# A change to a kernel

A Trainium2 kernel in raw Bass. Each change is traced through the code before it is run; then its result is given, and at the end why.

## The inputs

From the reference program:

~~~python
kernel_name = 'mk_lm_tower_d2_tok_ids256_r4_9b1fdd'
~~~

The reference program's inputs, by name, type and shape:

~~~text
x: int32 [1, 2048]
L0_tok_ple_table: float32 [32000, 512]
L0_attn_ln_gamma: float32 [64]
L0_attn_ln_beta: float32 [64]
L0_attn_in_proj_w: float32 [256, 64]
L0_attn_conv_w: float32 [128, 1, 4]
L0_attn_conv_b: float32 [128]
L0_attn_x_proj_w: float32 [36, 128]
L0_attn_dt_proj_w: float32 [128, 4]
L0_attn_dt_proj_b: float32 [128]
L0_attn_A_log: float32 [128, 16]
L0_attn_D: float32 [128]
L0_attn_out_proj_w: float32 [64, 128]
L0_attn_gate_w: float32 [64, 64]
L0_attn_gate_b: float32 [64]
L0_ffn_w1s: float32 [255, 64]
L0_ffn_b1s: float32 [255]
L0_ffn_w2s: float32 [255, 64, 64]
L0_ffn_b2s: float32 [255, 64]
L1_attn_Wq: float32 [64, 512]
L1_attn_bq: float32 [512]
L1_attn_Wk: float32 [64, 512]
L1_attn_bk: float32 [512]
L1_attn_Wv: float32 [64, 512]
L1_attn_bv: float32 [512]
L1_attn_Wu: float32 [512, 64]
L1_attn_bu: float32 [64]
L1_ffn_gate_w: float32 [64, 16]
L1_ffn_gate_b: float32 [16]
L1_ffn_w1: float32 [16, 64, 128]
L1_ffn_b1: float32 [16, 128]
L1_ffn_w2: float32 [16, 128, 64]
L1_ffn_b2: float32 [16, 64]
L1_ffn_gamma: float32 [64]
L1_ffn_beta: float32 [64]
~~~

## The kernel

This version passes the check below. Parts that the changes do not touch are left out, as marked.

~~~python
from contextlib import ExitStack
import concourse.bass as bass
from concourse import mybir
F32 = mybir.dt.float32
BF16 = mybir.dt.bfloat16
I32 = mybir.dt.int32
U32 = mybir.dt.uint32
ALU = mybir.AluOpType
ACT = mybir.ActivationFunctionType
AX_X = mybir.AxisListType.X
P = 128
SEED = 1
BANK = 512
NEG = -1.0e30
class Steps:
    def __init__(self, eng, sem):
        self.eng, self.sem, self.n = eng, sem, 0
    def did(self, ins):
        ins.then_inc(self.sem, 1)
        self.n += 1
        return self.n
    def after(self, n=None):
        self.eng.wait_ge(self.sem, self.n if n is None else n)
def tower_kernel(nc, a, out):
    T = a["x"].shape[1]
    V, HID = a["L0_tok_ple_table"].shape
    E = a["L0_attn_gate_w"].shape[0]
    LAYER = 3
    NT = T // P
    NCH = T // BANK
    TPC = BANK // P
    DI = a["L0_attn_D"].shape[0]
    DS = a["L0_attn_A_log"].shape[1]
    KC = a["L0_attn_conv_w"].shape[2]
    RK = a["L0_attn_dt_proj_w"].shape[1]
    NH = a["L1_attn_Wq"].shape[1] // E
    NP = NH // 2
    NE = a["L1_ffn_gate_w"].shape[1]
    FF = a["L1_ffn_w1"].shape[2]
    ND = a["L0_ffn_w1s"].shape[0]
    NDP = ND + 1
    DL = NDP.bit_length() - 1
    NG = NDP // 32
    EPS = 1e-5
    with ExitStack() as ctx:
        def sb(name, shape, dt=F32):
            return ctx.enter_context(nc.sbuf_tensor(name, shape, dt))
        def sem(name):
            return ctx.enter_context(nc.semaphore(name))
        ps = ctx.enter_context(nc.psum_tensor("ps", [P, 8, BANK], F32))
        arena = sb("arena", [P, 26 * 1024])
        taken = {"mamba": 0, "tree": 0, "attention": 0, "moe": 0}
        def part(stage, shape, dt=F32):
            n = 1
            for d in shape[1:]:
                n *= d
            words = n * mybir.dt.size(dt) // 4
            v = arena[0:shape[0], taken[stage]:taken[stage] + words]
            taken[stage] += words
            if dt != F32:
                v = v.bitcast(dt)
            if len(shape) == 2:
                return v
            names = "abcd"[:len(shape) - 1]
            return v.rearrange(f"p ({' '.join(names)}) -> p {' '.join(names)}", **dict(zip(names[1:], shape[2:])))
        ident = sb("ident", [P, P])
# ... lines 67 to 69 left out
        mask_k = sb("mask_k", [P, P], BF16)
        sel = sb("sel", [96, 32, P], BF16)
        iota_e = sb("iota_e", [P, NE])
        h0 = sb("h0", [P, NT, E])
        h1 = sb("h1", [P, NT, E])
        h3 = sb("h3", [P, NT, E])
        cen = sb("cen", [P, NT, E])
        sq = sb("sq", [P, NT, E])
        xn = sb("xn", [P, NT, E])
        stat = sb("stat", [P, 8, NT])
        xt = sb("xt", [P, T])
# ... lines 81 to 83 left out
        rows = sb("rows", [P, NT], U32)
# ... lines 85 to 117 left out
        dA = part("mamba", [DI, 2, BANK])
# ... lines 119 to 134 left out
        s_const = sem("constants_ready")
# ... lines 136 to 164 left out
        s_scan = sem("scan_done")
        s_dbu = sem("dbu_done")
        s_hc = sem("hc_ready")
        s_yac = sem("hc_accumulated")
        s_y = sem("y_gated")
        s_op = sem("out_projected")
        s_mo = sem("gated_out")
        s_mt = sem("out_turned")
        s_h1 = sem("h1_ready")
        w1n = part("tree", [P, 2, E])
        w1T = part("tree", [P, NDP])
        b2n = part("tree", [P, 2, E])
        w2n = part("tree", [P, NDP // 2, E])
        sel2 = part("tree", [96, 16, 2, E], BF16)
        ls = part("tree", [P, NT, DL])
        pw = part("tree", [P, NT, DL])
        pmT = part("tree", [P, 2, T])
        zz = part("tree", [P, 4, BANK])
        bcg = part("tree", [96, 2, T], BF16)
        tw0 = taken["tree"]
        sc = part("tree", [P, NT, NDP])
        taken["tree"] = tw0
        parts = part("tree", [P, 2, 3, T], BF16)
        taken["tree"] = tw0 + NT * NDP
        mk = part("tree", [P, NT, NDP])
        taken["tree"] = tw0 + 2 * 3 * T // 2
        rem = part("tree", [P, T])
        s_tpad = sem("tree_pads_zeroed")
        s_wt = sem("tree_weights_loaded")
        s_w2n = sem("tree_w2_loaded")
# ... lines 195 to 197 left out
        s_sce = sem("tree_scores_in_sbuf")
        s_ls = sem("tree_path_scores")
        s_pw = sem("tree_path_weights")
        s_pm = sem("tree_node_weights")
        s_pmp = sem("tree_node_weights_turned")
        s_pmT = sem("tree_node_weights_in_sbuf")
        s_parts = sem("tree_parts")
        s_bg = sem("tree_group_loaded_even")
        s_bg1 = sem("tree_group_loaded_odd")
        s_zb = sem("tree_weight_broadcast")
        s_z = sem("tree_z_ready")
        s_zu = sem("tree_z_used")
        s_sum = sem("tree_summed")
        s_h2 = sem("h2_ready")
        s_xr = sem("xt_pads_restored")
        wqk = sb("wqk", [P, 2, NH * E])
        wv = sb("wv", [P, NH * E])
        wu = sb("wu", [E + 1, NH, E + 1])
# ... lines 216 to 226 left out
        on = sb("on", [P, TPC, E])
# ... lines 228 to 231 left out
        s_ke = sem("kv_in_sbuf")
# ... lines 233 to 236 left out
        s_mr = sem("row_max_in_q")
        s_st = sem("scores_turned")
        s_ex = sem("exp_done")
        s_av = sem("av_step")
        s_ot = sem("av_in_sbuf")
        s_pj = sem("head_projected")
# ... lines 243 to 269 left out
        s_hg = sem("expert_gated")
        s_m2 = sem("expert_down")
        s_mm = sem("moe_summed")
        s_yt = sem("moe_in_sbuf")
        s_ytp = sem("moe_turned")
        s_ya = sem("moe_added")
        s_fin = sem("result_ready")
        s_out = sem("result_stored")
        UNITS = [(h, ic) for ic in range(NCH) for h in range(2)]
        NSTEP = sum(4 * (ic + 1) for _, ic in UNITS)
        FIRST = [sum(4 * (ic + 1) for _, ic in UNITS[:n]) for n in range(len(UNITS) + 1)]
        block = ctx.enter_context(nc.Block())
        @block.sync
        def _(sp):
            def load(dst, src, s):
                sp.dma_start(dst, src).then_inc(s, 16)
            load(ids[:, :], a["x"].rearrange("b (c p) -> (b c) p", p=P), s_ids)
            col = lambda ap: ap.rearrange("(p o) -> p o", o=1)
# ... lines 288 to 296 left out
                (gam[:, :], col(a[m + "ln_gamma"])), (bet[:, :], col(a[m + "ln_beta"])),
            ):
                load(dst, src, s_wm)
            sp.wait_ge(s_wpad, 1)
            row = lambda ap: ap.rearrange("(o n) -> o n", o=1)
            m = "L1_attn_"
            for dst, src in (
# ... lines 304 to 318 left out
            ):
                load(dst, src, s_we)
            sp.wait_ge(s_tpad, 1)
            m = "L0_ffn_"
            for dst, src in (
                (w1n[:, 0, :], a[m + "w1s"][0:P, :]), (w1n[0:ND - P, 1, :], a[m + "w1s"][P:ND, :]),
                (w1T[E:E + 1, 0:ND], row(a[m + "b1s"])),
                (b2n[:, 0, :], a[m + "b2s"][0:P, :]), (b2n[0:ND - P, 1, :], a[m + "b2s"][P:ND, :]),
            ):
                load(dst, src, s_wt)
            pairs = a[m + "w2s"][0:ND - 1].rearrange("(q h) d o -> h d q o", h=2)
            for q0 in range(0, NDP // 2, 32):
                q1 = min(q0 + 32, ND // 2)
                for h in range(2):
                    load(w2n[h * E:(h + 1) * E, q0:q1, :], pairs[h, :, q0:q1, :], s_w2n)
            load(w2n[0:E, ND // 2, :], a[m + "w2s"][ND - 1], s_w2n)
            sp.wait_ge(s_parts, 2)
            for g in range(NG):
                if g >= 2:
                    sp.wait_ge(s_zu, (g - 1) * 16 * NCH + SEED)
                r = 32 * (g % 4)
                for k in range(3):
                    load(bcg[32 * k:32 * k + 32, g % 2, :], parts[r:r + 32, g // 4, k, :], (s_bg, s_bg1)[g % 2])
            sp.wait_ge(s_fin, 1)
            sp.dma_start(out.rearrange("b (c p) d -> p (b c) d", p=P), xn[:, :, :]).then_inc(s_out, 16)
            sp.wait_ge(s_out, 16)
        N_WM, N_WA, N_WE, N_WT, N_W2 = 13 * 16, 8 * 16, 8 * 16, 5 * 16, 9 * 16
        @block.gpsimd
        def _(pool):
            st = Steps(pool, step_g)
            st.did(pool.memset(ident[:, :], 0.0))
            st.after()
            pool.affine_select(out=ident[:, :], in_=ident[:, :], compare_op=ALU.not_equal, fill=1.0,
                               base=0, pattern=[[-1, P]], channel_multiplier=1).then_inc(s_ident, 1)
            pool.wait_ge(s_ident, 1)
            for t in (wqk[E:P], wv[E:P], gw[E:P], w1[E:P], b2[:, :]):
# ... lines 355 to 372 left out
                    in_=a["L0_tok_ple_table"].rearrange("v (k e) -> (v k) e", e=E),
                    in_offset=bass.IndirectOffsetOnAxis(ap=rows[:, c:c + 1], axis=0),
                ).then_inc(s_emb, 16)
            for t, fill in ((identb, 1.0), (nident, -1.0)):
                st.did(pool.affine_select(out=t[:, :], in_=t[:, :], compare_op=ALU.not_equal, fill=fill,
                                          base=0, pattern=[[-1, P]], channel_multiplier=1))
            st.did(pool.affine_select(out=mask_q[:, :], in_=mask_q[:, :], compare_op=ALU.is_gt, fill=NEG,
# ... lines 380 to 387 left out
            st.after()
            pool.sem_inc(s_const, 1)
            pool.wait_ge(s_h1, 2 * NCH + SEED)
            for t in (w1T[:, :], b2n[:, :, :], w1n[:, 1, :], w2n[E:P, ND // 2, :]):
                st.did(pool.memset(t, 0.0))
                st.after()
            pool.sem_inc(s_tpad, 1)
            st.did(pool.memset(sel2[:, :, :, :], 0.0))
            for part in range(3):
                st.after()
                st.did(pool.affine_select(out=sel2[:, :, :, :], in_=sel2[:, :, :, :], compare_op=ALU.not_equal,
                                          fill=1.0, base=-32 * part, pattern=[[-2, 16], [-1, 2], [0, E]],
                                          channel_multiplier=1))
            st.after()
            pool.sem_inc(s_tpad, 1)
            pool.wait_ge(s_h2, 1)
            st.did(pool.memset(qa[E:P, :, :], 0.0))
            st.did(pool.memset(ka[E:P, :, :], 0.0))
# ... lines 406 to 409 left out
            pool.wait_ge(s_apad, 1)
            pool.wait_ge(s_wa, N_WA)
            with pool.Fori(0, NP) as p:
                pool.wait_ge(s_hd, p * len(UNITS) + SEED)
                pool.tensor_copy(wpair[:, :, :], wqk[:, :, bass.ds(p * P, P)]).then_inc(s_qs, 1)
                pool.tensor_copy(wupair[:, :, :], wu[:, bass.ds(p * 2, 2), :]).then_inc(s_qs, 1)
        @block.tensor
        def _(pe):
            for s in (s_yac, s_op, s_mt, s_av, s_pj, s_zu, s_m2, s_ytp):
                pe.sem_inc(s, SEED)
            def turn_tokens(k):
                pe.wait_ge(s_xn, k + 1)
                for c in range(NT):
                    last = pe.transpose(ps[0:E, c // TPC, (c % TPC) * P:(c % TPC + 1) * P], xn[:, c, :], ident[:, :])
                    if c % TPC == TPC - 1:
                        last.then_inc(s_xtp, 1)
            pe.wait_ge(s_ident, 1)
            pe.wait_ge(s_idr, 1)
            pe.transpose(ps[:, 7, 0:NT], idr[:, :], ident[0:NT, 0:NT]).then_inc(s_idt, 1)
            pe.wait_ge(s_wm, N_WM)
            pe.wait_ge(s_wtap, 1)
            for k in range(2):
# ... lines 432 to 466 left out
            with pe.Fori(0, NCH) as c:
# ... lines 468 to 487 left out
                for r in range(TPC):
                    last = pe.matmul(ps[:, 6, r * E:(r + 1) * E], mo[:, r * P:(r + 1) * P], ident[0:E, 0:E],
                                     start=True, stop=True)
                last.then_inc(s_mt, 1)
            turn_tokens(1)
            pe.wait_ge(s_wt, N_WT)
            for k in range(2):
                m = pe.transpose(ps[0:E, 7, k * P:(k + 1) * P], w1n[:, k, :], ident[:, :])
# ... lines 496 to 498 left out
            for c in range(NT):
                pe.matmul(ps[:, (4 + c // 2) % 8, (c % 2) * NDP:(c % 2) * NDP + ND], xt[:, c * P:(c + 1) * P],
                          w1T[:, 0:ND], start=True, stop=True).then_inc(s_sc, 1)
            pe.wait_ge(s_sce, NT // 2)
            pe.wait_ge(s_pm, 1)
            for k in range(2):
                for c in range(NT):
                    m = pe.transpose(ps[:, 4 * k + c // TPC, (c % TPC) * P:(c % TPC + 1) * P],
                                     sc[:, c, k * P:(k + 1) * P], ident[:, :])
                    if c % TPC == TPC - 1:
                        m.then_inc(s_pmp, 1)
            pe.wait_ge(s_pmT, 8)
            for c in range(NT):
                pe.matmul(ps[:, 4 + c // 8, (c % 8) * E:(c % 8 + 1) * E], pmT[:, 0, c * P:(c + 1) * P],
                          b2n[:, 0, :], start=(c % 8 == 0), stop=False)
            pe.wait_ge(s_w2n, N_W2)
            pe.wait_ge(s_tpad, 2)
            NU = 16 * NCH
            with pe.Fori(0, NG // 2) as g2:
                for gi in range(2):
                    pe.wait_ge((s_bg, s_bg1)[gi], g2 * 48 + 48)
                    for v in range(NU + 2):
                        if v < NU:
                            q, c = divmod(v, NCH)
                            pe.wait_ge(s_z, (g2 * 2 * NU + gi * NU + v - 3 if gi or v >= 4 else g2 * 2 * NU) + SEED)
                            pe.matmul(ps[:, v % 4, :], sel2[:, q, :, :].rearrange("p h e -> p (h e)"),
                                      bcg[:, gi, c * BANK:(c + 1) * BANK], start=True, stop=True).then_inc(s_zb, 1)
                        if v >= 2:
                            q, c = divmod(v - 2, NCH)
                            pe.wait_ge(s_z, g2 * 2 * NU + gi * NU + v - 1 + SEED)
                            for r in range(TPC):
                                i = c * TPC + r
                                m = pe.matmul(ps[:, 4 + i // 8, (i % 8) * E:(i % 8 + 1) * E],
                                              zz[:, (v - 2) % 4, r * P:(r + 1) * P],
                                              w2n[:, bass.ds(g2 * 32 + (gi * 16 + q), 1), :].rearrange("p o e -> p (o e)"),
                                              start=False, stop=False)
                            m.then_inc(s_zu, 1)
            for c in range(NT):
                m = pe.matmul(ps[:, 4 + c // 8, (c % 8) * E:(c % 8 + 1) * E], pmT[:, 1, c * P:(c + 1) * P],
                              b2n[:, 1, :], start=False, stop=(c % 8 == 7))
            m.then_inc(s_sum, 1)
            turn_tokens(2)
            pe.wait_ge(s_xt, 3 * NCH)
            pe.wait_ge(s_xr, 1)
            pe.wait_ge(s_wa, N_WA)
            def scores_max(p, n, k):
                h, ic = UNITS[n]
                g = FIRST[n] + k
                r, jc = divmod(k, ic + 1)
                w = BANK if jc < ic else (r + 1) * P
                q0 = ic * BANK + r * P
                pe.wait_ge(s_mxd, (p * NSTEP + g - 1 if g >= 2 else p * NSTEP) + SEED)
                m = pe.matmul(ps[:, g % 2, 0:w], qa[:, h, q0:q0 + P], ka[:, h, jc * BANK:jc * BANK + w],
                              start=True, stop=jc < ic)
                if jc == ic:
                    m = pe.matmul(ps[:, g % 2, r * P:(r + 1) * P], identb[:, :], mask_q[:, :], start=False, stop=True)
                m.then_inc(s_sm, 1)
            def scores_turned(p, n, k):
                h, ic = UNITS[n]
                g = FIRST[n] + k
                lo = max(0, k - 4 * ic) * P
                bank = 2 + g % 4
                pe.wait_ge(s_ex, (p * NSTEP + g - 3 if g >= 4 else p * NSTEP) + SEED)
                m = pe.matmul(ps[:, bank, lo:BANK], ka[:, h, k * P:(k + 1) * P],
                              qa[:, h, ic * BANK + lo:(ic + 1) * BANK], start=True, stop=k < 4 * ic)
                if k >= 4 * ic:
                    m = pe.matmul(ps[:, bank, lo:lo + P], identb[:, :], mask_k[:, :], start=False, stop=True)
                m.then_inc(s_st, 1)
            def values(p, n, k):
                h, ic = UNITS[n]
                g = FIRST[n] + k
                lo = max(0, k - 4 * ic) * P
                if k == 0:
                    pe.wait_ge(s_ot, p * len(UNITS) + n + SEED)
                pe.wait_ge(s_ex, p * NSTEP + g + 1 + SEED)
                m = pe.matmul(ps[0:E + 1, 6, lo:BANK], va[:, k, h, :], pt[:, g % 4, lo:BANK],
                              start=(k == 0), stop=(k == 4 * ic + 3))
                m.then_inc(s_av, 1)
            def project(p, n):
                pe.wait_ge(s_ot, p * len(UNITS) + n + 1 + SEED)
                pe.wait_ge(s_hd, p * len(UNITS) + n + SEED)
                for r in range(TPC):
                    m = pe.matmul(ps[:, 7, r * (E + 1):(r + 1) * (E + 1)], ot[:, r * P:(r + 1) * P],
                                  wupair[:, UNITS[n][0], :], start=True, stop=True)
                m.then_inc(s_pj, 1)
# ... lines 584 to 633 left out
            with pe.Fori(0, NCH) as c:
                for e in range(NE + 1):
# ... lines 636 to 641 left out
                    if e == 0:
                        pe.wait_ge(s_yt, c + SEED)
                        pe.matmul(ps[0:E, 4, :], b2[:, :], gT[:, bass.ds(c * BANK, BANK)], start=True, stop=False)
                    else:
                        pe.wait_ge(s_hg, c * NE + e + SEED)
                        pe.matmul(ps[0:E, 4, :], w2[:, e - 1, :], hg[:, (e - 1) % 2, :],
                                  start=False, stop=(e == NE)).then_inc(s_m2, 1)
                pe.wait_ge(s_yt, c + 1 + SEED)
                pe.wait_ge(s_ya, c + SEED)
                for r in range(TPC):
                    m = pe.matmul(ps[:, 5, r * E:(r + 1) * E], yt[:, r * P:(r + 1) * P], ident[0:E, 0:E],
                                  start=True, stop=True)
                m.then_inc(s_ytp, 1)
        @block.scalar
        def _(act):
            for s in (s_ex, s_ot, s_yt):
                act.sem_inc(s, SEED)
            def ln_std(k):
                act.wait_ge(s_var, k + 1)
                act.activation(stat[:, 3, :], stat[:, 2, :], ACT.Sqrt).then_inc(s_std, 1)
            def turned(k):
                for c in range(NCH):
                    act.wait_ge(s_xtp, k * NCH + c + 1)
                    act.activation(xt[0:E, c * BANK:(c + 1) * BANK], ps[0:E, c, :], ACT.Copy).then_inc(s_xt, 1)
            act.wait_ge(s_wm, N_WM)
            act.activation(neg_a[:, :], alog[:, :], ACT.Exp).then_inc(step_s, 1)
            act.wait_ge(step_s, 1)
# ... lines 669 to 704 left out
                act.activation(b, b, ACT.Exp, scale=-1.0).then_inc(step_s, 1)
                act.wait_ge(step_s, 3 + c)
                act.activation(b, b, ACT.Ln, bias=1.0).then_inc(s_ln1, 1)
            with act.Fori(0, NCH) as c:
                for s in range(DS):
                    if s == 0:
                        act.wait_ge(s_dcur, c + 1)
                    act.wait_ge(s_scan, (c * DS + s - 1 if s >= 2 else c * DS) + SEED)
                    act.activation(dA[:, s % 2, :], dcur[:, :], ACT.Exp,
                                   scale=neg_a[:, s:s + 1]).then_inc(s_da, 1)
            ln_std(2)
            act.wait_ge(s_w1p, 1)
            act.activation(w1T[0:E, 0:ND], ps[0:E, 7, 0:ND], ACT.Copy).then_inc(s_w1T, 1)
            turned(1)
            for b in range(NT // 2):
                act.wait_ge(s_sc, 2 * b + 2)
                act.activation(sc[:, 2 * b:2 * b + 2, 0:ND],
                               ps[:, (4 + b) % 8, :].rearrange("p (c n) -> p c n", n=NDP)[:, :, 0:ND], ACT.Copy)\
                   .then_inc(s_sce, 1)
            act.wait_ge(s_ls, 1)
            act.activation(ls[:, :, :], ls[:, :, :], ACT.Abs).then_inc(s_pw, 1)
            act.wait_ge(s_pw, 1)
            act.activation(pw[:, :, :], ls[:, :, :], ACT.Gelu).then_inc(s_pw, 1)
            for b in range(8):
                act.wait_ge(s_pmp, b + 1)
                act.activation(pmT[:, b // 4, (b % 4) * BANK:(b % 4 + 1) * BANK], ps[:, b, :], ACT.Copy)\
                   .then_inc(s_pmT, 1)
            ln_std(3)
            turned(2)
            with act.Fori(0, NP) as p:
                for c in range(NCH):
                    act.wait_ge(s_qkp, p * 2 * NCH + c + 1)
                    act.activation(qa[0:E, 0, c * BANK:(c + 1) * BANK], ps[0:E, c, :], ACT.Copy, scale=float(E) ** -0.5)
                    act.activation(qa[0:E, 1, c * BANK:(c + 1) * BANK], ps[E:P, c, :], ACT.Copy,
                                   scale=float(E) ** -0.5).then_inc(s_qe, 1)
                for n, (h, ic) in enumerate(UNITS):
                    for k in range(4 * (ic + 1)):
                        g = FIRST[n] + k
                        lo = max(0, k - 4 * ic) * P
                        act.wait_ge(s_st, p * NSTEP + g + 1)
                        act.wait_ge(s_av, (p * NSTEP + g - 3 if g >= 4 else p * NSTEP) + SEED)
                        act.activation(pt[:, g % 4, lo:BANK], ps[:, 2 + g % 4, lo:BANK], ACT.Exp).then_inc(s_ex, 1)
                    act.wait_ge(s_av, p * NSTEP + FIRST[n + 1] + SEED)
                    if n >= 1:
# ... lines 749 to 756 left out
            with act.Fori(0, NCH) as c:
                for e in range(NE):
                    act.wait_ge(s_m1, c * NE + e + 1)
                    act.wait_ge(s_hg, (c * NE + e - 1 if e >= 2 else c * NE) + SEED)
                    act.activation(hr[:, e % 2, :], ps[:, e % 2, :], ACT.Relu).then_inc(s_rl, 1)
                act.wait_ge(s_m2, c * NE + NE + SEED)
                act.wait_ge(s_ytp, c + SEED)
                act.activation(yt[:, :], ps[0:E, 4, :], ACT.Copy).then_inc(s_yt, 1)
            ln_std(5)
        @block.vector
        def _(dve):
            st = Steps(dve, step_v)
            for s in (s_dbu, s_hc, s_y, s_h1, s_mxd, s_mx4, s_hd,
                      s_z, s_hg, s_ya, s_scan, s_mr, s_mo, s_ke):
                dve.sem_inc(s, SEED)
            def wide(col):
                return col.unsqueeze(2).to_broadcast([P, NT, E])
            def layernorm(src, dst, k):
                st.after()
                st.did(dve.tensor_reduce(stat[:, 0, :], src, AX_X, ALU.add))
                st.after()
                st.did(dve.tensor_scalar(stat[:, 0, :], stat[:, 0, :], -1.0 / E, None, ALU.mult))
                st.after()
                st.did(dve.tensor_tensor(cen[:, :, :], src, wide(stat[:, 0, :]), ALU.add))
                st.after()
                st.did(dve.tensor_tensor(sq[:, :, :], cen[:, :, :], cen[:, :, :], ALU.mult))
                st.after()
                st.did(dve.tensor_reduce(stat[:, 1, :], sq[:, :, :], AX_X, ALU.add))
                st.after()
                dve.tensor_scalar(stat[:, 2, :], stat[:, 1, :], 1.0 / E, EPS, ALU.mult, ALU.add).then_inc(s_var, 1)
                dve.wait_ge(s_std, k + 1)
                st.did(dve.reciprocal(stat[:, 4, :], stat[:, 3, :]))
                st.after()
                st.did(dve.tensor_tensor(dst, cen[:, :, :], wide(stat[:, 4, :]), ALU.mult))
# ... lines 791 to 885 left out
            st.did(dve.memset(mk[:, :, ND:NDP], 0.0))
            dve.wait_ge(s_sce, NT // 2)
            st.did(dve.memset(sc[:, :, ND:NDP], 0.0))
            for i in range(DL - 1):
# ... lines 890 to 895 left out
                st.after()
                st.did(dve.tensor_tensor(left, mk[:, :, lo:lo + n], right, ALU.subtract))
            st.after()
            st.did(dve.tensor_tensor(sc[:, :, :], sc[:, :, :], mk[:, :, :], ALU.mult))
            st.after()
            for i in range(DL):
                lo, n = 2 ** i - 1, 2 ** i
                st.did(dve.tensor_reduce(ls[:, :, i:i + 1].rearrange("p c o -> p (c o)"), sc[:, :, lo:lo + n],
                                         AX_X, ALU.add))
            st.after()
            dve.sem_inc(s_ls, 1)
            dve.wait_ge(s_pw, 2)
            for i in range(DL):
                lo, n = 2 ** i - 1, 2 ** i
                st.did(dve.tensor_tensor(sc[:, :, lo:lo + n], mk[:, :, lo:lo + n],
                                         pw[:, :, i:i + 1].to_broadcast([P, NT, n]), ALU.mult))
            st.after()
            dve.sem_inc(s_pm, 1)
            for c in range(NCH):
                st.did(dve.tensor_copy(xt[E:P, c * BANK:(c + 1) * BANK], xt[0:E, c * BANK:(c + 1) * BANK]))
            for k in range(2):
                dve.wait_ge(s_pmT, 8)
                st.did(dve.tensor_copy(parts[:, k, 0, :], pmT[:, k, :]))
                st.after()
                st.did(dve.tensor_tensor(rem[:, :], pmT[:, k, :], parts[:, k, 0, :], ALU.subtract))
                st.after()
                st.did(dve.tensor_copy(parts[:, k, 1, :], rem[:, :]))
                st.after()
                st.did(dve.tensor_tensor(rem[:, :], rem[:, :], parts[:, k, 1, :], ALU.subtract))
                st.after()
                st.did(dve.tensor_copy(parts[:, k, 2, :], rem[:, :]))
                st.after()
                dve.sem_inc(s_parts, 1)
            NU = 16 * NCH
            with dve.Fori(0, NG // 2) as g2:
                for v in range(2 * NU):
                    c = v % NCH
                    dve.wait_ge(s_zb, g2 * 2 * NU + v + 1)
                    dve.wait_ge(s_zu, (g2 * 2 * NU + v - 3 if v >= 4 else g2 * 2 * NU) + SEED)
                    dve.tensor_tensor(zz[:, v % 4, :], xt[:, c * BANK:(c + 1) * BANK], ps[:, v % 4, :], ALU.mult)\
                       .then_inc(s_z, 1)
            dve.wait_ge(s_sum, 1)
            hv = h1[:, :, :]
            for k in range(2):
                hv = h1[:, 8 * k:8 * k + 8, :]
                st.did(dve.tensor_tensor(hv, hv, ps[:, 4 + k, :].rearrange("p (r e) -> p r e", e=E), ALU.add))
            st.did(dve.memset(xt[E:P, :], 0.0))
            st.after()
            dve.sem_inc(s_h2, 1)
            dve.memset(xt[E:E + 1, :], 1.0).then_inc(s_xr, 1)
            layernorm(h1[:, :, :], xn[:, :, :], 3)
            st.after()
            dve.sem_inc(s_xn, 1)
            dve.wait_ge(s_wa, N_WA)
            st.did(dve.tensor_tensor(h3[:, :, :], h1[:, :, :], bub[:, :].unsqueeze(1).to_broadcast([P, NT, E]), ALU.add))
            st.after()
            def take_max(p, n, between=None):
                h, ic = UNITS[n]
                for k in range(4 * (ic + 1)):
# ... lines 955 to 967 left out
            def max_row(p, n):
                h, ic = UNITS[n]
                dve.wait_ge(s_mrp, p * len(UNITS) + n + 1)
                dve.tensor_copy(qa[E:E + 1, h, ic * BANK:(ic + 1) * BANK], ps[0:1, 7, :]).then_inc(s_mr, 1)
# ... lines 972 to 1081 left out
_INS = ['x', 'L0_tok_ple_table', 'L0_attn_ln_gamma', 'L0_attn_ln_beta', 'L0_attn_in_proj_w', 'L0_attn_conv_w',
# ... lines 1083 to 1087 left out
def kernel(**inputs):
# ... lines 1089 to 1094 left out
    for name in _INS:
        v = _np.ascontiguousarray(inputs[name])
        arrays[f"in_{name}"] = v
        args[name] = nc.dram_tensor(f"in_{name}", v.shape, _mybir.dt.from_np(v.dtype), kind="ExternalInput").ap()
    t = inputs["x"].shape[1]
    d = inputs["L0_attn_gate_w"].shape[0]
    out = nc.dram_tensor("out_h", (1, t, d), _mybir.dt.float32, kind="ExternalOutput").ap()
# ... lines 1102 to 1105 left out
~~~

## The check

Each version is built for the chip and then run in the instruction-level simulator with its race detector on. The run must end, and the outputs must be finite and agree with the reference within bounds. A version can fail by a data race, a semaphore race, a deadlock, NaN or inf, wrong values, a read of memory that it has not written, or a refusal by the build. The simulator fills memory that was never written with NaN and refuses most reads of bytes that still belong to an earlier tile.

## Change 1, to the kernel above

~~~diff
--- before.py
+++ after.py
@@ -40,7 +40,13 @@
     ND = a["L0_ffn_w1s"].shape[0]
     NDP = ND + 1
     DL = NDP.bit_length() - 1
-    NG = NDP // 32
+    NL = 2 ** (DL - 1)
+    BLK = 32
+    TS = -(-(T // BLK + NL) // (P // BLK * 8)) * 8
+    NB = TS * (P // BLK)
+    SH = BLK.bit_length() - 1
+    QN = [NL >> (2 * q) for q in range(DL // 2)]
+    PL = E + DL
     EPS = 1e-5
     with ExitStack() as ctx:
         def sb(name, shape, dt=F32):
@@ -70,6 +76,9 @@
         mask_k = sb("mask_k", [P, P], BF16)
         sel = sb("sel", [96, 32, P], BF16)
         iota_e = sb("iota_e", [P, NE])
+        iota_b = sb("iota_b", [P, 2])
+        onesb = sb("onesb", [P, P], BF16)
+        before = sb("before", [P, P], BF16)
         h0 = sb("h0", [P, NT, E])
         h1 = sb("h1", [P, NT, E])
         h3 = sb("h3", [P, NT, E])
@@ -174,21 +183,38 @@
         w1n = part("tree", [P, 2, E])
         w1T = part("tree", [P, NDP])
         b2n = part("tree", [P, 2, E])
-        w2n = part("tree", [P, NDP // 2, E])
-        sel2 = part("tree", [96, 16, 2, E], BF16)
+        w2q = [part("tree", [P, n * E]) for n in QN]
         ls = part("tree", [P, NT, DL])
         pw = part("tree", [P, NT, DL])
-        pmT = part("tree", [P, 2, T])
-        zz = part("tree", [P, 4, BANK])
-        bcg = part("tree", [96, 2, T], BF16)
+        pay = part("tree", [P, NT, PL])
+        offs = part("tree", [1, NB * len(QN)], I32)
+        cnt = part("tree", [P, NL], I32)
+        nbf, cumend, base, onesf = [sq[:, k * NL // E:(k + 1) * NL // E, :].rearrange("p c e -> p (c e)")
+                                    for k in range(4)]
+        slot = part("tree", [P, NT])
+        idf2 = part("tree", [P, 2, NT])
+        cnt_row = part("tree", [1, NB], I32)
+        slot_i = part("tree", [P, 3, NT], I32)
         tw0 = taken["tree"]
         sc = part("tree", [P, NT, NDP])
+        mk = part("tree", [P, NT, NDP])
+        tw1 = taken["tree"]
+        pmT = part("tree", [P, 2, T])
+        taken["tree"] = tw1
+        ohb = part("tree", [P, NT, NL], BF16)
+        pre = part("tree", [P, NT, NL], BF16)
+        rank = part("tree", [P, NT, NL])
         taken["tree"] = tw0
-        parts = part("tree", [P, 2, 3, T], BF16)
-        taken["tree"] = tw0 + NT * NDP
-        mk = part("tree", [P, NT, NDP])
-        taken["tree"] = tw0 + 2 * 3 * T // 2
-        rem = part("tree", [P, T])
+        xsb = part("tree", [P, TS, PL])
+        ob = part("tree", [P, TS, E])
+        tw2 = taken["tree"]
+        assert tw2 <= tw1
+        taken["tree"] = tw1
+        zz = part("tree", [P, 2, DL, E])
+        zt = part("tree", [P, 2, DL // 2, P])
+        res = cen
+        slots_x = nc.dram_tensor("slots_x", (P * TS, PL), F32, kind="Internal").ap()
+        slots_y = nc.dram_tensor("slots_y", (P * TS, E), F32, kind="Internal").ap()
         s_tpad = sem("tree_pads_zeroed")
         s_wt = sem("tree_weights_loaded")
         s_w2n = sem("tree_w2_loaded")
@@ -201,15 +227,28 @@
         s_pm = sem("tree_node_weights")
         s_pmp = sem("tree_node_weights_turned")
         s_pmT = sem("tree_node_weights_in_sbuf")
-        s_parts = sem("tree_parts")
-        s_bg = sem("tree_group_loaded_even")
-        s_bg1 = sem("tree_group_loaded_odd")
-        s_zb = sem("tree_weight_broadcast")
-        s_z = sem("tree_z_ready")
-        s_zu = sem("tree_z_used")
+        s_zero = sem("zeros_ready")
+        zeros = dA[:, :, :].rearrange("p a b -> p (a b)")[:, 0:TS // 4 * PL]
+        s_zf = sem("slots_zeroed")
+        s_cnt = sem("leaf_counts")
+        s_oh = sem("leaves_marked")
+        s_rkp = sem("ranks_in_psum")
+        s_slot = sem("slots_ready")
+        s_lc = sem("leaf_of_block")
+        s_lr = sem("leaf_of_block_turned")
+        s_offs = sem("block_offsets_ready")
+        s_pay = sem("payload_ready")
+        s_scat = sem("payload_scattered")
+        s_xs = sem("sorted_tokens_loaded")
+        s_z = sem("z_ready")
+        s_tz = sem("z_turned")
+        s_zt = sem("turned_z_in_sbuf")
+        s_blk = sem("tile_of_blocks_done")
+        s_ob = sem("results_in_sbuf")
+        s_obs = sem("results_stored")
+        s_res = sem("results_gathered")
         s_sum = sem("tree_summed")
         s_h2 = sem("h2_ready")
-        s_xr = sem("xt_pads_restored")
         wqk = sb("wqk", [P, 2, NH * E])
         wv = sb("wv", [P, NH * E])
         wu = sb("wu", [E + 1, NH, E + 1])
@@ -297,6 +336,10 @@
                 (gam[:, :], col(a[m + "ln_gamma"])), (bet[:, :], col(a[m + "ln_beta"])),
             ):
                 load(dst, src, s_wm)
+            sp.wait_ge(s_zero, 1)
+            for t0 in range(0, TS, TS // 4):
+                load(slots_x.rearrange("(p t) d -> p t d", t=TS)[:, t0:t0 + TS // 4, :],
+                     zeros[:, :].rearrange("p (t d) -> p t d", d=PL), s_zf)
             sp.wait_ge(s_wpad, 1)
             row = lambda ap: ap.rearrange("(o n) -> o n", o=1)
             m = "L1_attn_"
@@ -326,23 +369,20 @@
                 (b2n[:, 0, :], a[m + "b2s"][0:P, :]), (b2n[0:ND - P, 1, :], a[m + "b2s"][P:ND, :]),
             ):
                 load(dst, src, s_wt)
-            pairs = a[m + "w2s"][0:ND - 1].rearrange("(q h) d o -> h d q o", h=2)
-            for q0 in range(0, NDP // 2, 32):
-                q1 = min(q0 + 32, ND // 2)
+            for q, n in enumerate(QN):
+                load(w2q[q][0:E, :].rearrange("p (n o) -> p n o", o=E),
+                     a[m + "w2s"][n - 1:2 * n - 1].rearrange("n d o -> d n o"), s_w2n)
                 for h in range(2):
-                    load(w2n[h * E:(h + 1) * E, q0:q1, :], pairs[h, :, q0:q1, :], s_w2n)
-            load(w2n[0:E, ND // 2, :], a[m + "w2s"][ND - 1], s_w2n)
-            sp.wait_ge(s_parts, 2)
-            for g in range(NG):
-                if g >= 2:
-                    sp.wait_ge(s_zu, (g - 1) * 16 * NCH + SEED)
-                r = 32 * (g % 4)
-                for k in range(3):
-                    load(bcg[32 * k:32 * k + 32, g % 2, :], parts[r:r + 32, g // 4, k, :], (s_bg, s_bg1)[g % 2])
+                    load(w2q[q][E:P, :].rearrange("p (n h o) -> p n h o", h=2, o=E)[:, :, h, :],
+                         a[m + "w2s"][n // 2 - 1:n - 1].rearrange("n d o -> d n o"), s_w2n)
+            sp.wait_ge(s_scat, NT * 16)
+            load(xsb[:, :, :], slots_x.rearrange("(p t) d -> p t d", t=TS), s_xs)
+            sp.wait_ge(s_ob, TS // 2 + SEED)
+            load(slots_y.rearrange("(p t) d -> p t d", t=TS), ob[:, :, :], s_obs)
             sp.wait_ge(s_fin, 1)
             sp.dma_start(out.rearrange("b (c p) d -> p (b c) d", p=P), xn[:, :, :]).then_inc(s_out, 16)
             sp.wait_ge(s_out, 16)
-        N_WM, N_WA, N_WE, N_WT, N_W2 = 13 * 16, 8 * 16, 8 * 16, 5 * 16, 9 * 16
+        N_WM, N_WA, N_WE, N_WT, N_W2 = 13 * 16, 8 * 16, 8 * 16, 5 * 16, 3 * (DL // 2) * 16
         @block.gpsimd
         def _(pool):
             st = Steps(pool, step_g)
@@ -373,6 +413,14 @@
                     in_=a["L0_tok_ple_table"].rearrange("v (k e) -> (v k) e", e=E),
                     in_offset=bass.IndirectOffsetOnAxis(ap=rows[:, c:c + 1], axis=0),
                 ).then_inc(s_emb, 16)
+            pool.memset(zeros, 0.0).then_inc(s_zero, 1)
+            st.did(pool.memset(onesb[:, :], 1.0))
+            st.did(pool.iota(iota_b[:, :], [[P, 2]], base=0, channel_multiplier=1,
+                             allow_small_or_imprecise_dtypes=True))
+            st.did(pool.memset(before[:, :], 1.0))
+            st.after()
+            st.did(pool.affine_select(out=before[:, :], in_=before[:, :], compare_op=ALU.is_gt, fill=0.0,
+                                      base=0, pattern=[[1, P]], channel_multiplier=-1))
             for t, fill in ((identb, 1.0), (nident, -1.0)):
                 st.did(pool.affine_select(out=t[:, :], in_=t[:, :], compare_op=ALU.not_equal, fill=fill,
                                           base=0, pattern=[[-1, P]], channel_multiplier=1))
@@ -388,18 +436,21 @@
             st.after()
             pool.sem_inc(s_const, 1)
             pool.wait_ge(s_h1, 2 * NCH + SEED)
-            for t in (w1T[:, :], b2n[:, :, :], w1n[:, 1, :], w2n[E:P, ND // 2, :]):
+            for t in (w1T[:, :], b2n[:, :, :], w1n[:, 1, :]):
                 st.did(pool.memset(t, 0.0))
                 st.after()
             pool.sem_inc(s_tpad, 1)
-            st.did(pool.memset(sel2[:, :, :, :], 0.0))
-            for part in range(3):
-                st.after()
-                st.did(pool.affine_select(out=sel2[:, :, :, :], in_=sel2[:, :, :, :], compare_op=ALU.not_equal,
-                                          fill=1.0, base=-32 * part, pattern=[[-2, 16], [-1, 2], [0, E]],
-                                          channel_multiplier=1))
-            st.after()
-            pool.sem_inc(s_tpad, 1)
+            pool.wait_ge(s_zf, 4 * 16)
+            pool.wait_ge(s_pay, 1)
+            for c in range(NT):
+                pool.indirect_dma_start(
+                    out=slots_x, out_offset=bass.IndirectOffsetOnAxis(ap=rows[:, c:c + 1], axis=0),
+                    in_=pay[:, c, :], in_offset=None).then_inc(s_scat, 16)
+            pool.wait_ge(s_obs, 16)
+            for c in range(NT):
+                pool.indirect_dma_start(
+                    out=res[:, c, :], out_offset=None, in_=slots_y,
+                    in_offset=bass.IndirectOffsetOnAxis(ap=rows[:, c:c + 1], axis=0)).then_inc(s_res, 16)
             pool.wait_ge(s_h2, 1)
             st.did(pool.memset(qa[E:P, :, :], 0.0))
             st.did(pool.memset(ka[E:P, :, :], 0.0))
@@ -415,7 +466,7 @@
                 pool.tensor_copy(wupair[:, :, :], wu[:, bass.ds(p * 2, 2), :]).then_inc(s_qs, 1)
         @block.tensor
         def _(pe):
-            for s in (s_yac, s_op, s_mt, s_av, s_pj, s_zu, s_m2, s_ytp):
+            for s in (s_yac, s_op, s_mt, s_av, s_pj, s_blk, s_tz, s_m2, s_ytp):
                 pe.sem_inc(s, SEED)
             def turn_tokens(k):
                 pe.wait_ge(s_xn, k + 1)
@@ -499,6 +550,21 @@
             for c in range(NT):
                 pe.matmul(ps[:, (4 + c // 2) % 8, (c % 2) * NDP:(c % 2) * NDP + ND], xt[:, c * P:(c + 1) * P],
                           w1T[:, 0:ND], start=True, stop=True).then_inc(s_sc, 1)
+            pe.wait_ge(s_oh, 1)
+            pe.wait_ge(s_sce, NT // 2)
+            pe.matmul(ps[:, 6, 0:NL], onesb[:, :], pre[:, NT - 1, :], start=True, stop=True).then_inc(s_cnt, 1)
+            for c in range(NT):
+                dst = ps[:, c // TPC, (c % TPC) * NL:(c % TPC + 1) * NL]
+                m = pe.matmul(dst, before[:, :], ohb[:, c, :], start=True, stop=c == 0)
+                if c:
+                    m = pe.matmul(dst, onesb[:, :], pre[:, c - 1, :], start=False, stop=True)
+            m.then_inc(s_rkp, 1)
+            pe.wait_ge(s_lc, 1)
+            for k in range(2):
+                m = pe.matmul(ps[0:1, 7, k * P:(k + 1) * P], nbf[:, k:k + 1], ident[:, :], start=True, stop=True)
+            m.then_inc(s_lr, 1)
+            pe.wait_ge(s_offs, 1)
+            pe.wait_ge(s_slot, 1)
             pe.wait_ge(s_sce, NT // 2)
             pe.wait_ge(s_pm, 1)
             for k in range(2):
@@ -509,37 +575,38 @@
                         m.then_inc(s_pmp, 1)
             pe.wait_ge(s_pmT, 8)
             for c in range(NT):
-                pe.matmul(ps[:, 4 + c // 8, (c % 8) * E:(c % 8 + 1) * E], pmT[:, 0, c * P:(c + 1) * P],
-                          b2n[:, 0, :], start=(c % 8 == 0), stop=False)
+                for k in range(2):
+                    m = pe.matmul(ps[:, 4 + c // 8, (c % 8) * E:(c % 8 + 1) * E], pmT[:, k, c * P:(c + 1) * P],
+                                  b2n[:, k, :], start=(k == 0), stop=(k == 1))
+            m.then_inc(s_sum, 1)
             pe.wait_ge(s_w2n, N_W2)
-            pe.wait_ge(s_tpad, 2)
-            NU = 16 * NCH
-            with pe.Fori(0, NG // 2) as g2:
-                for gi in range(2):
-                    pe.wait_ge((s_bg, s_bg1)[gi], g2 * 48 + 48)
-                    for v in range(NU + 2):
-                        if v < NU:
-                            q, c = divmod(v, NCH)
-                            pe.wait_ge(s_z, (g2 * 2 * NU + gi * NU + v - 3 if gi or v >= 4 else g2 * 2 * NU) + SEED)
-                            pe.matmul(ps[:, v % 4, :], sel2[:, q, :, :].rearrange("p h e -> p (h e)"),
-                                      bcg[:, gi, c * BANK:(c + 1) * BANK], start=True, stop=True).then_inc(s_zb, 1)
-                        if v >= 2:
-                            q, c = divmod(v - 2, NCH)
-                            pe.wait_ge(s_z, g2 * 2 * NU + gi * NU + v - 1 + SEED)
-                            for r in range(TPC):
-                                i = c * TPC + r
-                                m = pe.matmul(ps[:, 4 + i // 8, (i % 8) * E:(i % 8 + 1) * E],
-                                              zz[:, (v - 2) % 4, r * P:(r + 1) * P],
-                                              w2n[:, bass.ds(g2 * 32 + (gi * 16 + q), 1), :].rearrange("p o e -> p (o e)"),
-                                              start=False, stop=False)
-                            m.then_inc(s_zu, 1)
-            for c in range(NT):
-                m = pe.matmul(ps[:, 4 + c // 8, (c % 8) * E:(c % 8 + 1) * E], pmT[:, 1, c * P:(c + 1) * P],
-                              b2n[:, 1, :], start=False, stop=(c % 8 == 7))
-            m.then_inc(s_sum, 1)
+            BT, NQ = P // BLK, len(QN)
+            place = [pe.alloc_register(f"place{i}") for i in range(BT * NQ)]
+            with pe.Fori(0, TS // 8) as it:
+                for v in range(9):
+                    if v < 8:
+                        pe.wait_ge(s_zt, (it * 8 + v - 1 if v >= 2 else it * 8) + SEED)
+                        pe.wait_ge(s_z, it * 8 + v + 1)
+                        for q in range(NQ):
+                            m = pe.matmul(ps[:, v % 2, q * P:(q + 1) * P],
+                                          zz[:, v % 2, 2 * q:2 * q + 2, :].rearrange("p k e -> p (k e)"),
+                                          ident[:, :], start=True, stop=True)
+                        m.then_inc(s_tz, 1)
+                    if v >= 1:
+                        w = v - 1
+                        pe.load(place, offs[0:1, bass.ds(it * (8 * BT * NQ) + w * BT * NQ, BT * NQ)])
+                        if w % 2 == 0:
+                            pe.wait_ge(s_ob, (it * 4 + w // 2 - 1 if w >= 4 else it * 4) + SEED)
+                        pe.wait_ge(s_zt, it * 8 + w + 1 + SEED)
+                        for b in range(BT):
+                            for q in range(NQ):
+                                o = pe.snap(place[b * NQ + q], min_val=0, max_val=(QN[q] - 1) * E)
+                                m = pe.matmul(ps[0:BLK, 2 + (w // 2) % 2, ((w % 2) * BT + b) * E:((w % 2) * BT + b + 1) * E],
+                                              zt[:, w % 2, q, b * BLK:(b + 1) * BLK], w2q[q][:, bass.ds(o, E)],
+                                              start=(q == 0), stop=(q == NQ - 1))
+                        m.then_inc(s_blk, 1)
             turn_tokens(2)
             pe.wait_ge(s_xt, 3 * NCH)
-            pe.wait_ge(s_xr, 1)
             pe.wait_ge(s_wa, N_WA)
             def scores_max(p, n, k):
                 h, ic = UNITS[n]
@@ -654,7 +721,7 @@
                 m.then_inc(s_ytp, 1)
         @block.scalar
         def _(act):
-            for s in (s_ex, s_ot, s_yt):
+            for s in (s_zt, s_ex, s_ot, s_yt):
                 act.sem_inc(s, SEED)
             def ln_std(k):
                 act.wait_ge(s_var, k + 1)
@@ -705,6 +772,7 @@
                 act.activation(b, b, ACT.Exp, scale=-1.0).then_inc(step_s, 1)
                 act.wait_ge(step_s, 3 + c)
                 act.activation(b, b, ACT.Ln, bias=1.0).then_inc(s_ln1, 1)
+            act.wait_ge(s_zf, 4 * 16)
             with act.Fori(0, NCH) as c:
                 for s in range(DS):
                     if s == 0:
@@ -729,6 +797,13 @@
                 act.wait_ge(s_pmp, b + 1)
                 act.activation(pmT[:, b // 4, (b % 4) * BANK:(b % 4 + 1) * BANK], ps[:, b, :], ACT.Copy)\
                    .then_inc(s_pmT, 1)
+            act.wait_ge(s_sum, 1)
+            with act.Fori(0, TS // 8) as it:
+                for v in range(8):
+                    act.wait_ge(s_tz, it * 8 + v + 1 + SEED)
+                    act.wait_ge(s_blk, (it * 8 + v - 1 if v >= 2 else it * 8) + SEED)
+                    act.activation(zt[:, v % 2, :, :].rearrange("p q s -> p (q s)"), ps[:, v % 2, :], ACT.Copy)\
+                       .then_inc(s_zt, 1)
             ln_std(3)
             turned(2)
             with act.Fori(0, NP) as p:
@@ -767,7 +842,7 @@
         def _(dve):
             st = Steps(dve, step_v)
             for s in (s_dbu, s_hc, s_y, s_h1, s_mxd, s_mx4, s_hd,
-                      s_z, s_hg, s_ya, s_scan, s_mr, s_mo, s_ke):
+                      s_ob, s_hg, s_ya, s_scan, s_mr, s_mo, s_ke):
                 dve.sem_inc(s, SEED)
             def wide(col):
                 return col.unsqueeze(2).to_broadcast([P, NT, E])
@@ -896,53 +971,109 @@
                 st.after()
                 st.did(dve.tensor_tensor(left, mk[:, :, lo:lo + n], right, ALU.subtract))
             st.after()
+            leaf = mk[:, :, NL - 1:ND]
+            st.did(dve.tensor_copy(ohb[:, :, :], leaf))
+            st.did(dve.tensor_copy(pre[:, 0, :], mk[:, 0, NL - 1:ND]))
+            for c in range(1, NT):
+                st.after()
+                st.did(dve.tensor_tensor(pre[:, c, :], pre[:, c - 1, :], ohb[:, c, :], ALU.add))
+            st.after()
+            dve.sem_inc(s_oh, 1)
             st.did(dve.tensor_tensor(sc[:, :, :], sc[:, :, :], mk[:, :, :], ALU.mult))
             st.after()
             for i in range(DL):
                 lo, n = 2 ** i - 1, 2 ** i
-                st.did(dve.tensor_reduce(ls[:, :, i:i + 1].rearrange("p c o -> p (c o)"), sc[:, :, lo:lo + n],
+                st.did(dve.tensor_reduce(ls[:, :, DL - 1 - i:DL - i].rearrange("p c o -> p (c o)"), sc[:, :, lo:lo + n],
                                          AX_X, ALU.add))
             st.after()
             dve.sem_inc(s_ls, 1)
+            st.did(dve.memset(onesf[:, :], 1.0))
+            dve.wait_ge(s_cnt, 1)
+            st.did(dve.tensor_scalar(cnt[:, :], ps[:, 6, 0:NL], float(BLK - 1), None, ALU.add))
+            st.after()
+            st.did(dve.tensor_scalar(cnt[:, :], cnt[:, :], SH, None, ALU.logical_shift_right))
+            st.after()
+            st.did(dve.tensor_copy(nbf[:, :], cnt[:, :]))
+            st.after()
+            st.did(dve.tensor_tensor_scan(cumend[:, :], onesf[:, :], nbf[:, :], 0.0, ALU.mult, ALU.add))
+            st.after()
+            st.did(dve.tensor_tensor(base[:, :], cumend[:, :], nbf[:, :], ALU.subtract))
+            st.after()
+            st.did(dve.tensor_scalar(base[:, :], base[:, :], float(BLK), None, ALU.mult))
+            dve.wait_ge(s_const, 1)
+            for k in range(2):
+                st.after()
+                st.did(dve.tensor_scalar(onesf[:, :], cumend[:, :], iota_b[:, k:k + 1], None, ALU.is_le))
+                st.after()
+                st.did(dve.tensor_reduce(nbf[:, k:k + 1], onesf[:, :], AX_X, ALU.add))
+            st.after()
+            dve.tensor_scalar(nbf[:, 0:2], nbf[:, 0:2], float(NL - 1), None, ALU.min).then_inc(s_lc, 1)
+            dve.wait_ge(s_rkp, 1)
+            for c in range(NCH):
+                st.did(dve.tensor_tensor(rank[:, c * TPC:(c + 1) * TPC, :], ps[:, c, :].rearrange("p (r n) -> p r n", n=NL),
+                                         base[:, :].unsqueeze(1).to_broadcast([P, TPC, NL]), ALU.add))
+            st.after()
+            st.did(dve.tensor_tensor(rank[:, :, :], rank[:, :, :], leaf, ALU.mult))
+            st.after()
+            st.did(dve.tensor_reduce(slot[:, :], rank[:, :, :], AX_X, ALU.add))
+            st.after()
+            st.did(dve.tensor_copy(slot_i[:, 0, :], slot[:, :]))
+            st.after()
+            st.did(dve.tensor_scalar(slot_i[:, 1, :], slot_i[:, 0, :], P.bit_length() - 1, None, ALU.logical_shift_right))
+            st.did(dve.tensor_scalar(slot_i[:, 2, :], slot_i[:, 0, :], P - 1, None, ALU.bitwise_and))
+            st.after()
+            st.did(dve.tensor_copy(idf2[:, 0, :], slot_i[:, 1, :]))
+            st.did(dve.tensor_copy(idf2[:, 1, :], slot_i[:, 2, :]))
+            st.after()
+            st.did(dve.scalar_tensor_tensor(slot[:, :], idf2[:, 1, :], float(TS), idf2[:, 0, :], ALU.mult, ALU.add))
+            st.after()
+            st.did(dve.tensor_copy(rows[:, :], slot[:, :]))
+            st.after()
+            dve.sem_inc(s_slot, 1)
+            dve.wait_ge(s_lr, 1)
+            st.did(dve.tensor_copy(cnt_row, ps[0:1, 7, 0:NB]))
+            offq = offs[:, :].rearrange("p (b q) -> p b q", q=len(QN))
+            for q in range(len(QN)):
+                st.after()
+                st.did(dve.tensor_scalar(offq[:, :, q], cnt_row, 2 * q, E.bit_length() - 1,
+                                         ALU.logical_shift_right, ALU.logical_shift_left))
+            st.after()
+            dve.sem_inc(s_offs, 1)
             dve.wait_ge(s_pw, 2)
             for i in range(DL):
                 lo, n = 2 ** i - 1, 2 ** i
                 st.did(dve.tensor_tensor(sc[:, :, lo:lo + n], mk[:, :, lo:lo + n],
-                                         pw[:, :, i:i + 1].to_broadcast([P, NT, n]), ALU.mult))
+                                         pw[:, :, DL - 1 - i:DL - i].to_broadcast([P, NT, n]), ALU.mult))
             st.after()
             dve.sem_inc(s_pm, 1)
-            for c in range(NCH):
-                st.did(dve.tensor_copy(xt[E:P, c * BANK:(c + 1) * BANK], xt[0:E, c * BANK:(c + 1) * BANK]))
-            for k in range(2):
-                dve.wait_ge(s_pmT, 8)
-                st.did(dve.tensor_copy(parts[:, k, 0, :], pmT[:, k, :]))
-                st.after()
-                st.did(dve.tensor_tensor(rem[:, :], pmT[:, k, :], parts[:, k, 0, :], ALU.subtract))
-                st.after()
-                st.did(dve.tensor_copy(parts[:, k, 1, :], rem[:, :]))
-                st.after()
-                st.did(dve.tensor_tensor(rem[:, :], rem[:, :], parts[:, k, 1, :], ALU.subtract))
-                st.after()
-                st.did(dve.tensor_copy(parts[:, k, 2, :], rem[:, :]))
-                st.after()
-                dve.sem_inc(s_parts, 1)
-            NU = 16 * NCH
-            with dve.Fori(0, NG // 2) as g2:
-                for v in range(2 * NU):
-                    c = v % NCH
-                    dve.wait_ge(s_zb, g2 * 2 * NU + v + 1)
-                    dve.wait_ge(s_zu, (g2 * 2 * NU + v - 3 if v >= 4 else g2 * 2 * NU) + SEED)
-                    dve.tensor_tensor(zz[:, v % 4, :], xt[:, c * BANK:(c + 1) * BANK], ps[:, v % 4, :], ALU.mult)\
-                       .then_inc(s_z, 1)
+            st.did(dve.tensor_copy(pay[:, :, 0:E], xn[:, :, :]))
+            st.did(dve.tensor_copy(pay[:, :, E:PL], pw[:, :, :]))
+            st.after()
+            dve.sem_inc(s_pay, 1)
             dve.wait_ge(s_sum, 1)
-            hv = h1[:, :, :]
             for k in range(2):
                 hv = h1[:, 8 * k:8 * k + 8, :]
                 st.did(dve.tensor_tensor(hv, hv, ps[:, 4 + k, :].rearrange("p (r e) -> p r e", e=E), ALU.add))
-            st.did(dve.memset(xt[E:P, :], 0.0))
+            dve.wait_ge(s_xs, 16)
+            with dve.Fori(0, TS // 8) as it:
+                for v in range(10):
+                    if v < 8:
+                        dve.wait_ge(s_tz, (it * 8 + v - 1 if v >= 2 else it * 8) + SEED)
+                        xv = xsb[:, bass.ds(it * 8 + v, 1), :]
+                        dve.tensor_tensor(zz[:, v % 2, :, :], xv[:, :, 0:E].to_broadcast([P, DL, E]),
+                                          xv[:, :, E:PL].rearrange("p o k -> p (o k)").unsqueeze(2).to_broadcast([P, DL, E]),
+                                          ALU.mult).then_inc(s_z, 1)
+                    if v % 2 == 1 and v >= 3:
+                        w = (v - 3) // 2
+                        dve.wait_ge(s_blk, it * 8 + 2 * w + 2 + SEED)
+                        pv = ps[0:BLK, 2 + w % 2, :].rearrange("p (t b e) -> p t b e", t=2, e=E)
+                        for b in range(P // BLK):
+                            last = dve.tensor_copy(ob[b * BLK:(b + 1) * BLK, bass.ds(it * 8 + 2 * w, 2), :], pv[:, :, b, :])
+                        last.then_inc(s_ob, 1)
+            dve.wait_ge(s_res, NT * 16)
+            st.did(dve.tensor_tensor(h1[:, :, :], h1[:, :, :], res[:, :, :], ALU.add))
             st.after()
             dve.sem_inc(s_h2, 1)
-            dve.memset(xt[E:E + 1, :], 1.0).then_inc(s_xr, 1)
             layernorm(h1[:, :, :], xn[:, :, :], 3)
             st.after()
             dve.sem_inc(s_xn, 1)
~~~

### Trace

1. The diff in order:
   - Constants NL, BLK, TS, NB, SH, QN, PL replace NG.
   - Buffers iota_b, onesb, before are added.
   - The tree arena is laid out anew: w2q, pay, offs, slot tables, sc, mk, then pmT over ohb/pre/rank, xsb/ob over sc/mk, and zz/zt over pmT. res aliases cen, four tables alias sq, and slots_x/slots_y are in DRAM.
   - Semaphores are replaced.
   - SP: zero load, w2q loads, xsb load, ob store; N_W2.
   - Pool: zeros and constants, scatter, gather; sel2 is dropped.
   - PE: seeds, counts, ranks, leaf row, bias matmuls, block loop; the s_xr wait is dropped.
   - ACT: seed, s_zf wait, zt loop.
   - DVE: seeds, marks, slots, offsets, payload, z loop, final add.

2. Sizes. `ps[:, 4 + k, :]` seen as 8 rows of E gives E=64, NT=16, T=2048, NCH=4. The tree matches ND=255, NDP=256, DL=8. So NL=128, TS=-((-192)//32)*8=48, NB=192, QN=[128,32,8,2], PL=72. Arena words: 128+256+128, w2q 170*64=10880, ls and pw 256, pay 1152, offs 768, cnt 128, slot 16, idf2 32, cnt_row 192, slot_i 48, so tw0=13984. sc and mk add 8192, so tw1=22176, and pmT ends at 26272. The arena has 26624 words, so 352 remain. xsb 3456 plus ob 3072 is 6528, and the assert holds.

3. Constants and zeros. Does PE read onesb before Pool has filled it? Pool increments s_const after `st.after()`, then writes s_tpad, SP loads s_wt behind that, and PE has waited `s_wt, N_WT`. That chain closes it. zeros lies in dA; SP waits s_zero, and ACT's first dA write waits `s_zf, 4 * 16`, four loads of 12 tiles. Closed.

4. Weights. For q=0 the lower half takes nodes 127..254, the upper half nodes 63..126, each twice; for q=3, nodes 1..2 and node 0. The reversed column `DL - 1 - i` puts level 7-2q at k=2q, so rows agree. There are 12 loads, and N_W2=3*4*16=192. Closed.

5. Counting. before[p,f] is 1 where f>p, so `before` against ohb counts earlier partitions, and pre adds earlier chunks, at most 16 in bf16, exact. Each rank group opens with start and closes before the next in its bank. The Trainium skill's PSUM page says a start clears bits of the bank, not data, so finished groups survive. Bank 6 and banks 0-3 are free since PE waited s_sce=8. Closed.

6. Slots. cnt=(n+31)>>5, a scan gives ends, base is 32 times the start. iota_b column k is block 128k+p; counting cumend<=b gives its leaf, clamped to 127. The row in bank 7 gives 192 values; offsets are (leaf>>2q)<<6, at most (QN[q]-1)*64. A slot s goes to row (s&127)*48+(s>>7), matching tile t, partition p. Every dependent DVE pair has `st.after()`. nbf, onesf in sq are this engine's, and PE's nbf read ends at s_lr before layernorm 3. Closed.

7. pmT over ohb, pre, rank. ACT writes pmT after s_pmp, whose transposes follow PE's s_slot wait (rank finished) and PE's own reads of ohb and pre. Closed. zz and zt over pmT half 0: DVE and ACT both wait s_sum, which the last bias matmul raises. Closed.

8. xsb over sc. xsb occupies tw0..tw0+3456, which is sc for c=0..12 and half of c=13. Who reads sc last? PE: `m = pe.transpose(..., sc[:, c, k * P:(k + 1) * P], ident[:, :])`, after `pe.wait_ge(s_pm, 1)`. Who writes xsb? SP: `sp.wait_ge(s_scat, NT * 16)` then `load(xsb[:, :, :], ...)`. Is there a path from the 32 transposes to that load? s_scat counts Pool's scatters, which wait s_zf=64 and s_pay. DVE raises s_pay after raising s_pm and two copies from xn and pw into pay; between s_pm and s_pay it waits for nothing from PE or ACT. SP's earlier waits, s_zero, s_wpad, s_tpad and the ones in the printed weight code, all precede the tree's scores. Neither s_pmp nor s_pmT is waited on by SP, Pool, or DVE before the load.

9. Could s_pm itself order it? s_pm is the start of the transposes, not their end. After s_pm, one branch goes PE transposes, s_pmp, ACT, s_pmT; the other goes DVE, s_pay, scatter, s_scat, load. They meet again only at s_sum and s_xs in DVE. In time, 32 transposes probably end before 16 scatters, so values would likely be right, but that is timing. The old code held SP back with `sp.wait_ge(s_parts, 2)`, behind s_pmT=8; that wait went with its block. The read and write stay unordered.

10. mk under ob and xsb: DVE's last mk read precedes s_pay, and ob is written by DVE after s_sum and s_xs. Closed. So only sc against xsb is exposed.

11. Block loop. it=0: v=0 and 1 need s_zt>=1 (seed) and s_z>=1, 2; v=2 needs s_zt>=2, tile 0 copied. zz reuse at v=2 needs s_tz>=2, and zt reuse needs s_blk>=2, tile 0 consumed. PE w=4 in bank 2 needs s_ob>=2, the first pair evacuated. At it=5, w=6 needs s_ob>=23, pair 21. DVE at v=3 waits s_blk>=3 after issuing z of tile 3; PE reaches tile 1 with only z of tile 2, so there is no cycle. s_ob ends at 24+1, what SP awaits. s_z is unseeded and its waits carry no SEED. Closed.

12. Tail. The gather writes cen after s_obs; cen's last reader is DVE's layernorm 2, which precedes s_pay. DVE waits s_res=256. xt pads are no longer overwritten, so dropping s_xr leaves them as set earlier. Operands look legal: DMA and Pool touch no PSUM, PE outputs go to PSUM, and PSUM reads take one input.

13. Weighing. Arithmetic, counts and space close. The one open place is the xsb load over sc, unordered with PE's transposes on every schedule; a detector that goes by ordering reports it whatever the timing. The forecast is a data race, with some chance that the detector sees only the actual timing.

Verdict before the run: it fails with a data race (chance of passing: 14 in 100).

### Result

The version failed with a data race.

~~~text
RaceCondition: Single-core race (core 0)
WRITE(arena) without proper synchronization with prior op READ(arena) which is PE instruction #330, but this WRITE is only synchronized with PE instructions through #329. The current op is SDMA packets on HWDGE queue of SP (qSPDynamicHW) engines 0,1,2,3,4,5,6,7,8,9,10,11,12,13,14,15 (#51 on engine 0).
Prior Instruction I-690 :  PE Matmult wait:S[tree_node_weights]>=1 out=[dt.float32@ps_set:[[4096, 128], [1, 128]]] in=[dt.float32@ident_set:[[128, 128], [1, 128]], dt.float32@arena_set+13984:[[26624, 128], [1, 128]]] start_tensor_calc=True stop_tensor_calc=True is_transpose=True tile_size=(128, 128) tile_position=(0, 0) 
Current Instruction I-107 :  SP DMACopy wait:S[payload_scattered]>=256 out=[dt.float32@arena_set+13984:[[26624, 128], [1, 3456]]] in=[dt.float32@slots_x_set:[[3456, 128], [1, 3456]]] queue=qSPDynamicHW mode=Copy oob_is_err=True cce_op=AluOpType.bypass single_packet=False ant_dge_precooked=True  update:S[sorted_tokens_loaded]+=16
~~~

## Trying a fix

Step 8 found this fault. The write is SP's I-107, loading xsb at arena word 13984 behind s_scat>=256; the read is I-690, PE instruction #330, transposing sc at that word. The s_pm path reaches only #329. SP must also wait for all eight s_pmp increments.

~~~diff
--- before.py
+++ after.py
@@ -376,4 +376,5 @@
                     load(w2q[q][E:P, :].rearrange("p (n h o) -> p n h o", h=2, o=E)[:, :, h, :],
                          a[m + "w2s"][n // 2 - 1:n - 1].rearrange("n d o -> d n o"), s_w2n)
+            sp.wait_ge(s_pmp, 8)
             sp.wait_ge(s_scat, NT * 16)
             load(xsb[:, :, :], slots_x.rearrange("(p t) d -> p t d", t=TS), s_xs)
~~~

The eighth s_pmp increment sits on the last of the 32 transposes, so the load of xsb follows every PE read of sc. PE reaches it through s_pm, s_slot and s_offs, none of which waits for this load, so no cycle arises. No space or existing count changes. The remaining risk is a fault hidden behind the load: the block loop with its register offsets, the gather, or the left-out attention setup. Chance of passing: 82 in 100.

The patched version passed the check.

The run confirms the added order; the patched version was not run on a chip. It is a cure, giving up only the overlap of the `xsb` load with the transposes. The cause's "SP must also wait for all eight s_pmp increments" is too strong: `sp.wait_ge(s_pmT, 8)` at the same place would serve, since ACT raises s_pmT only after waiting for each s_pmp count. The sentence "The s_pm path reaches only #329" is wrong as well: DVE raises `s_pm` for PE, so it carries no PE read to the load. PE's last signal that does reach the load is `s_lr`, raised before the transposes; DVE waits for it before it raises `s_pay`.

## Why change 1 failed

The rule comes from the message: a write needs an ordered path from the end of every earlier read of its bytes, and where the reader is another engine that path runs through semaphores. A signal that lets the read start gives no such path. Before the change, `sp.wait_ge(s_parts, 2)` gave it, behind DVE's `dve.wait_ge(s_pmT, 8)`. The Trainium skill's architecture page calls unsynced concurrent access to one memory a real hazard, but whether the load ever overtakes a transpose on a chip was not run.

The trace in hindsight. The trace's forecast was right. Step 8 decided it and step 9 tied it to the removed s_parts wait. Step 10 is false in "mk under ob and xsb": `xsb` ends at tw0+3456, 640 words before `mk`; only `ob` reaches it, covering the last 640 words of `sc` and 2432 of `mk`. Step 9's "values would likely be right" is a timing guess that no run tests. Step 12 rests on left-out lines for how the xt pads were set. The patched version's pass finds no fault, in this check, in the slot arithmetic, the block loop counts or the removal of s_xr.

To carry over. When a change lays a DMA destination over a buffer, or removes a wait in front of such a DMA, trace from the end of each engine's last read of the old buffer to a wait that precedes the DMA's issue; a wait that descends only from the signal that lets the read start does not order the read's end.
